# A change to a kernel

A Trainium2 kernel in raw Bass. Each change is traced through the code before it is run; then its result is given, and at the end why.

## The inputs

From the reference program:

~~~python
kernel_name = 'mk_decoder_postln_d2_seqx_r2_b5a53e'
~~~

The reference program's inputs, by name, type and shape:

~~~text
x: float32 [4, 1024, 512]
ctx_1024: float32 [4, 64, 512]
mask_Bx1xS2_if1: int32 [4, 1, 64]
L0_attn_Wq: float32 [512, 512]
L0_attn_Wk: float32 [512, 512]
L0_attn_Wv: float32 [512, 512]
L0_attn_Wo: float32 [512, 512]
L0_xattn_Wq: float32 [512, 512]
L0_xattn_bq: float32 [512]
L0_xattn_Wkv: float32 [512, 1024]
L0_xattn_bkv: float32 [1024]
L0_xattn_Wout: float32 [512, 512]
L0_xattn_bout: float32 [512]
L0_ffn_base_w: float32 [512, 512]
L0_ffn_base_b: float32 [512]
L0_ffn_lora_A: float32 [512, 8]
L0_ffn_lora_B: float32 [8, 8, 512]
L0_ffn_router_w: float32 [8, 512]
L0_ffn_router_b: float32 [8]
L1_attn_qkv_w: float32 [1536, 512]
L1_attn_qkv_b: float32 [1536]
L1_attn_proj_w: float32 [512, 512]
L1_attn_proj_b: float32 [512]
L1_ffn_w1: float32 [2048, 512]
L1_ffn_conv_w: float32 [2048, 1, 3]
L1_ffn_conv_b: float32 [2048]
L1_ffn_w2: float32 [512, 2048]
~~~

## The kernel

This version passes the check below. Parts that the changes do not touch are left out, as marked.

~~~python
from contextlib import ExitStack
import numpy as np
import concourse.bass as bass
from concourse import mybir
F32 = mybir.dt.float32
F32R = mybir.dt.float32r
BF16 = mybir.dt.bfloat16
F16 = mybir.dt.float16
F8 = mybir.dt.float8e4
I32 = mybir.dt.int32
ALU = mybir.AluOpType
ACT = mybir.ActivationFunctionType
AX = mybir.AxisListType
P = 128
B = 4
S = 1024
D = 512
H = 16
HD = D // H
C = D // P
G = P // HD
T = S // P
W = 2
WT = T // W
SK = 64
F = 2048
M = F // P
E8 = 8
SUB = 256
NSUB = S // SUB
DEPTH = 6
LAG = 3
LN_EPS = 1e-5
FLOW_EPS = 1e-6
NEG = -1e30
ROUND = 12582912.0
OFFSET = 1536.0
SCALE = float(HD) ** -0.5
LORA_SCALE = 2.0
STAGE_A, STAGE_B, STAGE_C, STAGE_D, STAGE_E, STAGE_F = range(6)
WEIGHTS = ["a_v", "a_k", "a_q", "a_o", "b_k", "b_v", "b_q", "b_o", "c_w", "d_q", "d_k", "d_v", "d_o"]
SLOTS = 4
SPLIT_ITEMS = [("a_key", 0), ("a_query", 0), ("a_query", 1), ("a_key", 1), ("a_query", 2), ("a_query", 3),
               ("a_query", 4), ("a_key", 2), ("a_query", 5), ("a_query", 6), ("a_key", 3), ("a_query", 7)]
Q_SLOTS = 4
class Ring:
    def __init__(self, nc, banks, filled, freed):
        self.banks, self.filled, self.freed = banks, filled, freed
        self.names, self.taken = [], 0
    def claim(self, pe, name):
        n = len(self.names)
        self.names.append(name)
        if n >= len(self.banks):
            pe.wait_ge(self.freed, n - len(self.banks) + 1)
        return self.banks[n % len(self.banks)]
    def take(self, eng, name):
        n = self.taken
        assert self.names[n] == name, (n, self.names[n], name)
        self.taken += 1
        eng.wait_ge(self.filled, n + 1)
        return self.banks[n % len(self.banks)]
    def count(self, name):
        return self.names.index(name) + 1
def schedule():
    steps = [("weight", i) for i in (1, 2, 0, 3)]
    steps += [("transpose", 0, t) for t in range(WT)] + [("a_key", 0), ("a_query", 0)]
    steps += [("transpose", 0, t) for t in range(WT, T)] + [("a_query", 1), ("a_key", 1)]
    steps += [("a_value", t) for t in range(WT)] + [("a_query", 2), ("a_max", 0), ("a_query", 3), ("a_shift", 0)]
    ahead = {0: [("a_query", 4)], 1: [("a_key", 2), ("weight", 4)], 2: [("a_query", 5), ("a_query", 6)],
             3: [("a_key", 3)], 4: [("a_query", 7), ("weight", 5)]}
    for n in range(W * C):
        steps += ahead.get(n, [])
        if n + 1 < W * C:
            steps.append(("a_max", n + 1))
        else:
            steps.append(("a_out", 0))
        steps.append(("a_attend", n))
        if n + 1 < W * C:
            steps.append(("a_shift", n + 1))
    steps += [("transpose", 1, t) for t in range(WT)]
    steps += [("weight", 6), ("b_load",), ("a_out", 1), ("b_context",), ("weight", 7), ("weight", 8), ("weight", 9),
              ("b_query", 0)]
    steps += [("transpose", 1, t) for t in range(WT, T)]
    steps += [("bias", 1, 0), ("bias", 1, 1), ("b_max", 0), ("b_query", 1), ("weight", 10), ("b_shift", 0), ("b_attend", 0), ("b_max", 1),
              ("b_out", 0), ("b_shift", 1), ("b_attend", 1)]
    steps += [("transpose", 2, t) for t in range(WT)]
    steps += [("c_load",), ("c_route", 0), ("b_out", 1), ("weight", 11), ("c_gate", 0)]
    steps += [("transpose", 2, t) for t in range(WT, T)]
    steps += [("bias", 2, 0), ("bias", 2, 1), ("c_route", 1), ("c_out", 0), ("c_gate", 1), ("d_load",), ("c_out", 1), ("weight", 12)]
    steps += [("transpose", 3, t) for t in range(WT)] + [("d_project", 0)]
    steps += [("transpose", 3, t) for t in range(WT, T)] + [("bias", 3, 0), ("bias", 3, 1), ("d_project", 1)]
    steps += [("d_turn", 0), ("d_turn", 1), ("d_turn", 2), ("d_sums",), ("d_total", 0), ("d_total", 1), ("d_turn", 3),
              ("d_spread", 0), ("d_total", 2), ("d_turn", 4), ("d_spread", 1), ("d_total", 3), ("d_turn", 5), ("d_spread", 2),
              ("d_turn", 6), ("d_spread", 3), ("d_turn", 7), ("d_sums2",), ("d_source", 0), ("d_source", 1), ("d_weigh", 0),
              ("d_weigh", 1), ("d_kv",)]
    for w in range(W):
        steps += [("d_attend", w, g) for g in range(C)] + [("d_out", w)]
        if w == 0:
            steps += [("transpose", 4, t) for t in range(WT)] + [("e_score", 0)]
    steps += [("transpose", 4, t) for t in range(WT, T)]
    steps += [("e_score", 1), ("e_out", 0), ("f_quantise", 0), ("e_out", 1)]
    at = {}
    for s in range(NSUB):
        last = s == NSUB - 1
        later = [(0, ("f_absmax", s, 0)), (4, ("f_absmax", s, 1)), (6, ("f_abs", s)), (8, ("f_scale", s)),
                 (30, ("f_out", s, 0)), (31, ("f_out", s, 1)), (33, ("f_norm", s, 0)), (34, ("f_norm", s, 1))]
        later += [(8 if last else 8 + 2 * i, ("f_times", s, i)) for i in range(M // 2)]
        later += [(11 + 4 * k, ("f_quant", s, k)) for k in range(4)]
        later += [(16 + 4 * k + t, ("f_part", s, t, k)) for k in range(4) for t in range(2)]
        for offset, step in later:
            at.setdefault(M * (s + 1) + offset, []).append(step)
    at.setdefault(5, []).append(("f_quantise", 1))
    for n in range(NSUB * M):
        steps += [("f_hidden", *divmod(n, M))] + at.pop(n, [])
    steps.append(("f_tail",))
    for n in sorted(at):
        steps += at[n]
    return steps
def prologue(nc, ctx, dram, sb, banks):
    def sem(name):
        return ctx.enter_context(nc.semaphore(name))
    loaded, w_loaded, summed, rows, total, unit, cast, tern, ternp, colsum, zeroed = (sem(n) for n in (
        "constants_loaded", "ffn_weights_loaded", "abs_summed", "abs_rows", "abs_total", "weight_unit", "constants_cast",
        "ternary_made", "ternary_part", "column_sums", "zeroed"))
    w1f, w2f = sb["w1f"], sb["w2f"]
    with nc.Block() as block:
        @block.sync
        def _(sp):
            for c in range(C):
                sp.dma_start(w1f[:, c, :], dram["w1"].rearrange("(c p) n -> c p n", p=P)[c]).then_inc(w_loaded, 16)
            for c in range(C):
                sp.dma_start(w2f[:, 4 * c:4 * c + 4, :],
                             dram["w2"].rearrange("(c m p) n -> c p m n", p=P, m=4)[c]).then_inc(w_loaded, 16)
            for name, dst in (("c_ident", sb["ident"]), ("c_blocks", sb["blocks"]), ("c_pairs", sb["pair_ones"]),
                              ("cw", sb["conv_w"]), ("cb", sb["conv_b"]), ("c_sel", sb["sel_f"])):
                sp.dma_start(dst[:], dram[name]).then_inc(loaded, 16)
            sp.dma_start(sb["mask_f"][:], dram["c_masks"]).then_inc(loaded, 16)
        @block.gpsimd
        def _(pool):
            nc.gpsimd.memset(sb["ones"][:], 1.0).then_inc(zeroed, 1)
            nc.gpsimd.memset(sb["half_pow"][:], -0.5).then_inc(zeroed, 1)
            nc.gpsimd.memset(sb["ones16"][:], 1.0).then_inc(zeroed, 1)
            nc.gpsimd.memset(sb["row_ones"][:], 1.0).then_inc(zeroed, 1)
            nc.gpsimd.memset(sb["off16"][:], -OFFSET / P).then_inc(zeroed, 1)
            nc.gpsimd.memset(sb["ctx_rows"][:], 0.0).then_inc(zeroed, 1)
            nc.gpsimd.memset(sb["offset_col"][:], OFFSET).then_inc(zeroed, 1)
            nc.gpsimd.memset(sb["flow_eps"][:], FLOW_EPS).then_inc(zeroed, 1)
            for i in range(2):
                nc.gpsimd.memset(sb["shift_rows"][:, i, :].bitcast(F32), 0.0).then_inc(zeroed, 1)
        @block.scalar
        def _(act):
            act.wait_ge(w_loaded, 16 * 2 * C)
            for i, w in enumerate((w1f, w2f)):
                src = w[:].rearrange("p a n -> p (a n)")
                for c in range(C):
                    if i + c:
                        act.wait_ge(summed, i * C + c)
                    nc.scalar.activation(sb["abs_scratch"][:], src[:, c * 2048:(c + 1) * 2048], ACT.Abs,
                                         accum_out=sb["abs_sum"][:, i * C + c:i * C + c + 1]).then_inc(summed, 1)
            act.wait_ge(loaded, 16 * 7)
            nc.scalar.copy(sb["sel_a"][:], sb["sel_f"][:]).then_inc(cast, 1)
            nc.scalar.copy(sb["ident16"][:], sb["ident"][:]).then_inc(cast, 1)
            nc.scalar.copy(sb["masks"][:], sb["mask_f"][:]).then_inc(cast, 1)
        @block.vector
        def _(dve):
            dve.wait_ge(summed, 2 * C)
            nc.vector.tensor_reduce(sb["abs_row"][:], sb["abs_sum"][:].rearrange("p (i c) -> p i c", i=2),
                                    AX.X, ALU.add).then_inc(rows, 1)
            dve.wait_ge(total, 1)
            nc.vector.tensor_scalar(sb["unit"][:], banks[0][:, 0:2], 1.0 / (D * F), 1e-5, ALU.mult, ALU.max)\
                .then_inc(unit, 1)
            dve.wait_ge(unit, 1)
            nc.vector.reciprocal(sb["unit_inv"][:], sb["unit"][:]).then_inc(unit, 1)
            dve.wait_ge(unit, 2)
            nc.vector.tensor_scalar(sb["unit127"][:], sb["unit"][:], 1.0 / 127.0, None, ALU.mult).then_inc(unit, 1)
            n = 0
            for i, (w, dst) in enumerate(((w1f, sb["w1"]), (w2f, sb["w2"]))):
                src, dst = (x[:].rearrange("p a n -> p (a n)") for x in (w, dst))
                for c in range(C):
                    a, b = c * 2048, (c + 1) * 2048
                    up = sb["tern_up"]
                    inv = sb["unit_inv"][:, i:i + 1]
                    if n:
                        dve.wait_ge(tern, n)
                    nc.vector.tensor_scalar(up[:], src[:, a:b], inv, 0.5, ALU.mult, ALU.is_gt).then_inc(ternp, 1)
                    nc.vector.tensor_scalar(src[:, a:b], src[:, a:b], inv, -0.5, ALU.mult, ALU.is_lt).then_inc(ternp, 1)
                    n += 1
                    dve.wait_ge(ternp, 2 * n)
                    nc.vector.tensor_tensor(dst[:, a:b], up[:], src[:, a:b], ALU.subtract, saturate=False).then_inc(tern, 1)
            dve.wait_ge(colsum, 1)
            nc.vector.tensor_copy(sb["col_sum"][:], banks[1]).then_inc(unit, 1)
        @block.tensor
        def _(pe):
            pe.wait_ge(rows, 1)
            pe.wait_ge(zeroed, 10)
            nc.tensor.matmul(banks[0][:, 0:2], sb["ones"][:], sb["abs_row"][:], start=True, stop=True)\
                .then_inc(total, 1)
            pe.wait_ge(tern, 2 * C)
            for m in range(M):
                last = nc.tensor.matmul(banks[1], sb["ones16"][:], sb["w2"][:, m, :], start=(m == 0), stop=(m == M - 1))
            last.then_inc(colsum, 1)
def sequence(nc, b, dram, sb, banks, sems, last_stage):
    steps = [s for s in schedule() if s[0] == "weight" or (s[0][0] in "abcdef"[:last_stage + 1] and s[0] != "bias") or
             (s[0] in ("transpose", "bias") and s[1] <= last_stage)]
    if last_stage < STAGE_F:
        steps = [s for s in steps if s[0] != "weight" or s[1] < {0: 4, 1: 8, 2: 9, 3: 13, 4: 13}[last_stage]]
    q = sems
    act_ring = Ring(nc, banks[0:3], q["act_ring_filled"], q["act_ring_freed"])
    dve_ring = Ring(nc, banks[3:6], q["dve_ring_filled"], q["dve_ring_freed"])
    heads_out, heads_sum = banks[6], banks[7]
    x, xT, ident, ones = sb["x"], sb["xT"], sb["ident"], sb["ones"]
    mask_q, mask_k = sb["masks"][:, 0, :], sb["masks"][:, 1, :]
    weights = {name: sb["weights"][:, i % SLOTS] for i, name in enumerate(WEIGHTS)}
    last_use = {"a_k": ("a_key", C - 1), "a_v": ("a_value", WT - 1), "a_q": ("a_query", W * C - 1),
                "a_o": ("a_out", T - 1), "b_k": ("b_key", C - 1), "b_v": ("b_value",), "b_q": ("b_query", 1, C - 1),
                "b_o": ("b_out", T - 1), "c_w": ("c_out", T - 1), "d_q": ("d_q", 1, C - 1), "d_k": ("d_k", 1, C - 1),
                "d_v": ("d_v", T - 1)}
    def ring_of(name):
        return dve_ring if name in dve_ring.names else act_ring
    def taken(eng, name):
        ring = ring_of(name)
        eng.wait_ge(ring.freed, ring.count(name))
    def written(eng, name):
        ring = ring_of(name)
        eng.wait_ge(ring.filled, ring.count(name))
    def xT_ready(eng, stage, t):
        taken(eng, ("transpose", stage, t))
    def weight_ready(eng, name):
        i = WEIGHTS.index(name)
        eng.wait_ge(q[f"weight_loaded{i % SLOTS}"], 16 * (i // SLOTS + 1))
    def split_moved(eng, name):
        item = SPLIT_ITEMS.index(name)
        eng.wait_ge(q[f"split_moved{item % 2}"], 256 * (item // 2 + 1))
    def heads(c):
        return slice(c * P, (c + 1) * P)
    def tokens(w):
        return slice(w * D, (w + 1) * D)
    def scale_hidden(engine, eng, s, i):
        taken(eng, ("f_scale", s))
        y = sb["f_y"][:, s % 2, 2 * i:2 * i + 2, :]
        if s == NSUB - 1 and i == 0:
            eng.wait_ge(q["f_scaled"], M // 2 * s)
        engine.tensor_tensor(y, y, sb["f_s2b"][:, None, :].broadcast_to([P, 2, SUB]), ALU.mult).then_inc(q["f_scaled"], 1)
    def b_attended(eng, n):
        w, g = divmod(n, C)
        if g % 2:
            written(eng, ("b_values", w, g))
        else:
            eng.wait_ge(q["attended"], 4 * W * C + n // 2 + 1)
    with nc.Block() as block:
        @block.tensor
        def _(pe):
            mm = nc.tensor.matmul
            def project(bank, weight, g, rhs, n):
                for c in range(C):
                    last = mm(bank[:, 0:n], weights[weight][:, c, heads(g)], rhs(c), start=(c == 0), stop=(c == C - 1))
                return last
            def rows(bank, lhsT, weight, stop=True):
                for c in range(C):
                    last = mm(bank, lhsT(c), weights[weight][:, c, :], start=(c == 0), stop=(stop and c == C - 1))
                return last
            def out_rows(stage, w, weight):
                weight_ready(pe, weight)
                for t in range(WT):
                    bank = dve_ring.claim(pe, (f"{'abcdef'[stage]}_out", w * WT + t))
                    rows(bank, lambda c: sb["mixed"][:, w, c, heads(t)], weight).then_inc(dve_ring.filled, 1)
            def attend_a(n, c):
                g = n // W
                taken(pe, ("a_score", n, c, G - 1))
                if c == 0 and n > 0:
                    pe.wait_ge(q["mixed_ready"], n)
                for j in range(G):
                    p = sb["exp"][:, (4 * c + j) % 8, 0:D - P * c]
                    r = slice(HD * j, HD * j + HD)
                    mm(heads_out[r, P * c:D], sb["a_v"][:, c, g * P + HD * j:g * P + HD * (j + 1)], p,
                       start=(c == 0), stop=(c == 3))
                    last = mm(heads_sum[r, P * c:D], ones[:, 0:HD], p, start=(c == 0), stop=(c == 3))
                last.then_inc(q["attended"], 1)
            def d_compact(bank, i, src, w):
                for g in range(C):
                    last = mm(bank[HD * g:HD * g + HD, :], sb["d_thin"][:, i, g, :], src[:, g, tokens(w)],
                              start=True, stop=True)
                last.then_inc(dve_ring.filled, 1)
            for step in steps:
# ... lines 285 to 356 left out
                elif kind == "b_context":
# ... lines 358 to 363 left out
                    rows(dve_ring.claim(pe, ("b_value",)), lambda c: sb["ctxT"][:, c, :], "b_v")\
                        .then_inc(dve_ring.filled, 1)
                elif kind == "b_query":
                    w, = arg
                    weight_ready(pe, "b_q")
                    xT_ready(pe, 1, WT * w + WT - 1)
                    for g in range(C):
                        project(act_ring.claim(pe, ("b_query", w, g)), "b_q", g, lambda c: xT[:, c, tokens(w)], D)\
                            .then_inc(act_ring.filled, 1)
                elif kind == "b_max":
                    w, = arg
                    taken(pe, ("b_query", w, C - 1))
                    pe.wait_ge(q["b_mask_ready"], 3)
                    pe.wait_ge(q["b_sel_ready"], 1)
                    for t in range(WT):
                        for half in range(2):
                            bank = dve_ring.claim(pe, ("b_max", w, t, half))
                            mm(bank, sb["row_ones"][:], sb["b_mask_row"][:], start=True, stop=False)
                            for i in range(2):
# ... lines 383 to 385 left out
                            last.then_inc(dve_ring.filled, 1)
                elif kind == "b_shift":
                    w, = arg
                    pe.wait_ge(q["b_max_ready"], w + 1)
# ... lines 390 to 392 left out
                    last.then_inc(dve_ring.filled, 1)
                elif kind == "b_attend":
                    w, = arg
                    def attend_b(g):
# ... lines 397 to 410 left out
                        last.then_inc(dve_ring.filled if g % 2 else q["attended"], 1)
                    taken(pe, ("b_shift", w))
                    taken(pe, ("b_value",))
                    for g in range(C):
# ... lines 415 to 422 left out
                    attend_b(C - 1)
                elif kind == "b_out":
                    w, = arg
                    pe.wait_ge(q["mixed_ready"], W * C + C // 2 * (w + 1))
                    taken(pe, ("b_values", w, C - 1))
                    out_rows(STAGE_B, w, "b_o")
                elif kind == "c_route":
                    w, = arg
                    if w == 0:
# ... lines 432 to 438 left out
                    last.then_inc(dve_ring.filled, 1)
                elif kind == "c_gate":
                    w, = arg
                    pe.wait_ge(q["c_gated"], w + 1)
# ... lines 443 to 445 left out
                    last.then_inc(act_ring.filled, 1)
                elif kind == "c_out":
                    w, = arg
                    weight_ready(pe, "c_w")
                    for t in range(WT):
                        bank = dve_ring.claim(pe, ("c_out", WT * w + t))
                        rows(bank, lambda c: xT[:, c, heads(WT * w + t)], "c_w", stop=False)
                        if t == 0:
                            taken(pe, ("c_gate", w))
                            pe.wait_ge(q["c_pad"], 2)
                        mm(bank, sb["c_gmT"][:, heads(t)], sb["c_lb"][:], start=False, stop=True)\
                            .then_inc(dve_ring.filled, 1)
# ... lines 458 to 608 left out
        def _(act):
            run, copy = nc.scalar.activation, nc.scalar.copy
            def split_source(name):
                item = SPLIT_ITEMS.index(name)
                bank = act_ring.take(act, name)
                if item >= 2:
                    act.wait_ge(q["split_done"], 2 * (item - 1))
                copy(sb["kq"][:, item % 2, :], bank).then_inc(act_ring.freed, 1)
            def silu(n):
                s, m = divmod(n, M)
                i = n % DEPTH
                act.wait_ge(q["f_conv_done"], n + 2)
                if s >= 2 and m % 4 == 0:
                    act.wait_ge(q["f_hq_ready"], 4 * (s - 2) + m // 4 + 1)
                run(sb["f_y"][:, s % 2, m:m + 2, :], sb["f_a"][:, i:i + 2, :], ACT.Silu).then_inc(q["f_silu_done"], 1)
            for step in steps:
# ... lines 625 to 644 left out
                elif kind == "b_context":
# ... lines 646 to 648 left out
                    for g in range(C):
                        bank = act_ring.take(act, ("b_key", g))
                        for j in range(G):
                            r = slice(HD * j, HD * j + HD)
                            last = run(sb["b_k"][r, g, SK * j:SK * j + SK], bank[r, 0:SK], ACT.Identity,
                                       bias=sb["b_bias"][r, C + g:C + g + 1])
                        last.then_inc(act_ring.freed, 1)
                elif kind == "b_query":
                    w, = arg
                    for g in range(C):
                        run(sb["b_q"][:, g, tokens(w)], act_ring.take(act, ("b_query", w, g)), ACT.Identity,
                            bias=sb["b_bias"][:, g:g + 1]).then_inc(act_ring.freed, 1)
                elif kind == "b_attend":
                    w, = arg
                    if w == 0:
                        act.wait_ge(q["b_mask_ready"], 3)
                    for g in range(C):
                        for a in range(2):
# ... lines 667 to 670 left out
                            run(sb["b_exp"][:, (2 * g + a) % 4, :], bank, ACT.Exp, scale=SCALE,
                                bias=sb["b_mask_col"][:]).then_inc(act_ring.freed, 1)
                elif kind == "c_gate":
                    w, = arg
                    copy(sb["c_gmT"][:], act_ring.take(act, step)).then_inc(act_ring.freed, 1)
                elif kind == "c_route":
                    w, = arg
                    act.wait_ge(q["c_logits_ready"], w + 1)
                    run(sb["c_e"][:], sb["c_lg"][:], ACT.Exp).then_inc(q["c_exp_ready"], 1)
                elif kind == "d_project":
# ... lines 681 to 683 left out
                    for i, name in enumerate(("d_q", "d_k")):
                        dst = (sb["d_qT"], sb["d_kT"])[i]
                        for g in range(C):
                            run(dst[:, g, tokens(w)], act_ring.take(act, (name, w, g)), ACT.Sigmoid,
                                bias=sb["d_bias"][:, C * i + g:C * i + g + 1],
                                accum_out=sb["d_sum"][:, 1 - i, w, g:g + 1]).then_inc(act_ring.freed, 1)
                elif kind == "d_turn":
# ... lines 691 to 699 left out
                elif kind == "d_attend":
# ... lines 701 to 703 left out
                    if n >= 4:
                        taken(act, ("d_attend", 0, n - 4))
                    run(sb["d_inv"][:, n % 4, :], bank, ACT.Sigmoid, bias=sb["d_sink_const"][:, g:g + 1])\
                        .then_inc(act_ring.freed, 1)
                elif kind == "e_score":
# ... lines 709 to 726 left out
                elif kind == "f_hidden":
# ... lines 728 to 734 left out
                    run(sb["f_a"][:, i, :], g[:, 1:SUB + 1], ACT.Identity, scale=sb["conv_w"][:, m, 1:2],
                        bias=sb["conv_b"][:, m:m + 1]).then_inc(q["f_tap_done"], 1)
                    run(sb["f_z"][:, i, :], g[:, 0:SUB], ACT.Copy, scale=sb["conv_w"][:, m, 0:1]).then_inc(q["f_tap_done"], 1)
                    if n >= LAG and n % 2 == 1:
# ... lines 739 to 743 left out
                elif kind == "f_quant":
# ... lines 745 to 748 left out
                    run(sb["f_hq"][:, s % 2, 4 * k:4 * k + 4, :], sb["f_y"][:, s % 2, 4 * k:4 * k + 4, :], ACT.Identity,
                        bias=sb["offset_col"][:]).then_inc(q["f_hq_ready"], 1)
        @block.vector
        def _(dve):
            v = nc.vector
            done = [0]
            def link(ins):
                done[0] += 1
                ins.then_inc(q["dve_step"], 1)
                dve.wait_ge(q["dve_step"], done[0])
            def step_of(ins):
                done[0] += 1
                ins.then_inc(q["dve_step"], 1)
                return done[0]
            def add_and_stats(stage, t, residual):
                if stage == STAGE_F:
                    dve.wait_ge(q["f_out_filled"], t + 1)
                    residual(t, banks[6 + t % 2]).then_inc(q["f_out_taken"], 1)
                    dve.wait_ge(q["f_out_taken"], t + 1)
                else:
                    bank = dve_ring.take(dve, (f"{'abcdef'[stage]}_out", t))
                    residual(t, bank).then_inc(dve_ring.freed, 1)
                    dve.wait_ge(dve_ring.freed, dve_ring.taken)
                link(v.bn_stats(sb["bn"][:, t, :], x[:, t, :]))
                v.bn_aggr(sb["stats"][:, t, :], sb["bn"][:, t, :]).then_inc(q["stats_ready"], 1)
            def normalise(stage, t):
                dve.wait_ge(q["rstd_ready"], 2 * (stage * T + t + 1))
                v.tensor_scalar(x[:, t, :], x[:, t, :], sb["stats"][:, t, 0:1], sb["rstd"][:, t:t + 1],
                                ALU.subtract, ALU.mult).then_inc(q["x_normed"], 1)
            def layer_norm(stage, tiles, residual):
                for i, t in enumerate(tiles):
                    add_and_stats(stage, t, residual)
                    if i:
                        normalise(stage, tiles[i - 1])
                normalise(stage, tiles[-1])
            def add_rows(stage):
                def residual(t, bank):
                    if stage in (STAGE_B, STAGE_C, STAGE_D):
                        dve.wait_ge(q["bias_added"], (stage - 1) * T + t + 1)
                    return v.tensor_tensor(x[:, t, :], bank, x[:, t, :], ALU.add)
                return residual
            def window(w):
                return range(WT * w, WT * w + WT)
            def eps_weights(sums, out, blocks):
                link(v.scalar_tensor_tensor(sb["d_tot"][:], sums[:, 0, :], FLOW_EPS, sums[:, 1, :], ALU.add, ALU.add))
                v.tensor_tensor(out, blocks, sb["d_tot"][:, :, None].broadcast_to([P, *out.shape[1:]]), ALU.mult)\
                    .then_inc(q["d_weights_ready"], 1)
            blocks = sb["blocks"][:, None, :].broadcast_to([P, C, P])
            thin_blocks = sb["blocks"][:].rearrange("p (r k) -> p r k", k=4)[:, None, :, 0].broadcast_to([P, C, HD])
            def last_tap(n):
                m, i = n % M, n % DEPTH
                dve.wait_ge(q["f_tap_done"], 2 * n + 1)
                v.scalar_tensor_tensor(sb["f_a"][:, i, :], sb["f_g"][:, i, 2:SUB + 2], sb["conv_w"][:, m, 2:3],
                                       sb["f_a"][:, i, :], ALU.mult, ALU.add).then_inc(q["f_tap2_done"], 1)
            for step in steps:
# ... lines 804 to 826 left out
                elif kind == "b_context":
# ... lines 828 to 834 left out
                    for i in range(2):
# ... lines 836 to 839 left out
                        last.then_inc(dve_ring.freed if i else q["b_mask_ready"], 1)
                elif kind == "b_max":
                    w, = arg
                    for t in range(WT):
                        for half in range(2):
                            bank = dve_ring.take(dve, ("b_max", w, t, half))
                            if w == 1 and t + half == 0:
                                taken(dve, ("b_shift", 0))
                            v.tensor_reduce(sb["b_neg_max"][:, t, 8 * half:8 * half + 8],
                                            bank.rearrange("p (h k) -> p h k", h=8), AX.X, ALU.max, negate=True)\
                                .then_inc(dve_ring.freed, 1)
                    dve.wait_ge(dve_ring.freed, dve_ring.taken)
                    v.scalar_tensor_tensor(sb["b_neg_max"][:], sb["b_neg_max"][:], -0.1 * NEG, sb["b_neg_max"][:],
                                           ALU.is_lt, ALU.mult).then_inc(q["b_max_ready"], 1)
                elif kind == "b_shift":
                    w, = arg
                    v.tensor_copy(sb["shift_rows"][0:H, w, :], dve_ring.take(dve, step)[0:H, :])\
                        .then_inc(dve_ring.freed, 1)
                elif kind == "b_attend":
                    w, = arg
                    for g in range(C):
# ... lines 861 to 875 left out
                        v.tensor_tensor(sb["mixed"][:, w, g, :], out, sb["recip"][:], ALU.mult)\
                            .then_inc(dve_ring.freed if odd else q["mixed_ready"], 1)
                elif kind == "b_out":
                    layer_norm(STAGE_B, window(arg[0]), add_rows(STAGE_B))
                elif kind == "c_route":
                    w, = arg
                    bank = dve_ring.take(dve, step)[:, 0:16 * WT].rearrange("p (t k) -> p t k", t=WT)
                    lg, mid, red, mx = sb["c_lg"], sb["c_mid"], sb["c_red"], sb["c_mx"]
                    if w == 0:
                        dve.wait_ge(q["c_loaded"], 16 * 5)
                        dve.wait_ge(q["c_pad"], 2)
                    link(v.tensor_tensor(lg[:], bank[:, :, 0:E8], sb["c_rb"][:, None, :].broadcast_to([P, WT, E8]), ALU.add))
                    v.tensor_scalar(mid[:], bank[:, :, E8:16], LORA_SCALE, None, ALU.mult).then_inc(dve_ring.freed, 1)
# ... lines 889 to 896 left out
                    if w == 1:
                        written(dve, ("c_gate", 0))
                    for t in range(WT):
                        last = v.tensor_tensor(sb["c_gm"][:, t, 0:64].rearrange("p (e r) -> p e r", e=E8),
                                               sb["c_gate16"][:, t, :, None].broadcast_to([P, E8, E8]),
                                               mid[:, t, None, :].broadcast_to([P, E8, E8]), ALU.mult)
                    last.then_inc(q["c_gated"], 1)
                elif kind == "c_out":
                    layer_norm(STAGE_C, window(arg[0]), add_rows(STAGE_C))
                elif kind == "d_project":
# ... lines 907 to 990 left out
                    dve.wait_ge(q["e_exp_ready"], w + 1)
                    link(v.tensor_reduce(sb["e_r"][:, w, :], sb["e_p"][:, w, :, 0:SK], AX.X, ALU.add))
                    link(v.reciprocal(sb["e_r"][:, w, :], sb["e_r"][:, w, :]))
                elif kind == "e_out":
                    w, = arg
                    layer_norm(STAGE_E, window(w), lambda t, bank: v.scalar_tensor_tensor(
                        x[:, t, :], bank, sb["e_r"][:, w, t % WT:t % WT + 1], x[:, t, :], ALU.mult, ALU.add))
                elif kind == "f_quantise":
                    w, = arg
                    am, sc = sb["f_ax"][:, w, :], sb["f_sx"][:]
                    dve.wait_ge(q["x_normed"], STAGE_E * T + WT * (w + 1))
                    link(v.tensor_reduce(am, x[:, WT * w:WT * w + WT, :], AX.X, ALU.max, apply_absolute_value=True))
                    link(v.tensor_scalar(am, am, 1e-5, None, ALU.max))
                    link(v.reciprocal(sc, am))
                    link(v.tensor_scalar(sc, sc, 127.0, None, ALU.mult))
                    v.tensor_scalar(am, am, sb["unit127"][:, 0:1], None, ALU.mult).then_inc(q["f_unit_ready"], 1)
                    for t in range(WT):
                        if WT * w + t > 0:
                            dve.wait_ge(q["f_xq_ready"], WT * w + t)
                        link(v.tensor_scalar(sb["f_tmp"][:], x[:, WT * w + t, :], sc[:, t:t + 1], ROUND, ALU.mult, ALU.add))
                        if WT * w + t >= 2:
                            written(dve, ("f_turn", WT * w + t - 2))
                        v.tensor_scalar(sb["f_xq"][:, t % 2, :], sb["f_tmp"][:], -ROUND, None, ALU.add)\
                            .then_inc(q["f_xq_ready"], 1)
                elif kind == "f_hidden":
                    s, m = arg
                    n = M * s + m
                    if m == 0 and s < W:
                        dve.wait_ge(q["f_pad"], 4)
                        taken(dve, ("f_unit", s))
                    bank = dve_ring.take(dve, step)
                    if n >= DEPTH:
                        dve.wait_ge(q["f_tap_done"], 2 * (n - DEPTH + 1))
                        dve.wait_ge(q["f_tap2_done"], n - DEPTH + 1)
                    v.tensor_tensor(sb["f_g"][:, n % DEPTH, :], bank[:, 0:SUB + 2],
                                    sb["f_unit"][:, SUB * s:SUB * s + SUB + 2], ALU.mult).then_inc(dve_ring.freed, 1)
                    if n > 0:
                        last_tap(n - 1)
                elif kind == "f_tail":
                    last_tap(NSUB * M - 1)
                elif kind == "f_absmax":
                    s, half = arg
                    dve.wait_ge(q["f_silu_done"], M // 2 * s + M // 4 * (half + 1))
                    if half == 0 and s > 0:
                        taken(dve, ("f_abs", s - 1))
                    y = sb["f_y"][:, s % 2, M // 2 * half:M // 2 * (half + 1), :]
                    v.tensor_reduce(sb["f_am"][:, half, :], y.rearrange("p m n -> p n m"), AX.X, ALU.max,
                                    apply_absolute_value=True).then_inc(q["f_absmax_ready"], 1)
                    if half == 1:
                        dve.wait_ge(q["f_absmax_ready"], 3 * s + 2)
                        v.tensor_tensor(sb["f_am"][:, 0, :], sb["f_am"][:, 0, :], sb["f_am"][:, 1, :], ALU.max)\
                            .then_inc(q["f_absmax_ready"], 1)
                elif kind == "f_abs":
                    s, = arg
                    bank = dve_ring.take(dve, step)
                    am, sc = sb["f_ah"], sb["f_sh"]
                    link(v.tensor_reduce(am[:], bank[:, 0:SUB].rearrange("p (i n) -> p i n", i=2), AX.X, ALU.max))
                    v.tensor_scalar(am[:], am[:], 1e-5, None, ALU.max).then_inc(dve_ring.freed, 1)
                    dve.wait_ge(dve_ring.freed, dve_ring.taken)
                    link(v.reciprocal(sc[:], am[:]))
                    link(v.tensor_scalar(sc[:], sc[:], 127.0, None, ALU.mult))
                    link(v.tensor_scalar(sb["f_uh"][:, s % 2, :], am[:], sb["unit127"][:, 1:2], None, ALU.mult))
                    written(dve, ("f_scale", s - 1) if s else ("f_unit", 1))
                    for i in range(2):
                        v.tensor_scalar(sb["f_diag"][:, i, :], ident[:], sc[:, i:i + 1], None, ALU.mult)\
                            .then_inc(q["f_diag_ready"], 1)
                elif kind == "f_times":
                    s, i = arg
                    if s == NSUB - 1:
                        scale_hidden(nc.vector, dve, s, i)
                elif kind == "f_out":
                    s, t = arg
                    add_and_stats(STAGE_F, 2 * s + t, lambda t, bank: v.scalar_tensor_tensor(
                        x[:, t, :], bank, sb["f_uh"][:, s % 2, t % 2:t % 2 + 1], x[:, t, :], ALU.mult, ALU.add))
                elif kind == "f_norm":
                    normalise(STAGE_F, 2 * arg[0] + arg[1])
        @block.gpsimd
        def _(pool):
            g_ = nc.gpsimd
            def rstd(stage, tiles):
                for t in tiles:
                    n = stage * T + t
                    pool.wait_ge(q["stats_ready"], n + 1)
                    g_.tensor_scalar(sb["var"][:, t:t + 1], sb["stats"][:, t, 1:2], LN_EPS, None, ALU.add)\
                        .then_inc(q["rstd_ready"], 1)
                    pool.wait_ge(q["rstd_ready"], 2 * n + 1)
                    g_.tensor_tensor(sb["rstd"][:, t:t + 1], sb["var"][:, t:t + 1], sb["half_pow"][:], ALU.pow)\
                        .then_inc(q["rstd_ready"], 1)
            def split(name):
                item = SPLIT_ITEMS.index(name)
                taken(pool, name)
                if item >= 2:
                    pool.wait_ge(q[f"split_moved{item % 2}"], 256 * (item // 2))
                hi, lo = (sb["parts"][:, item % 2, i, :] for i in range(2))
                g_.tensor_copy(hi, sb["kq"][:, item % 2, :]).then_inc(q["split_done"], 1)
                pool.wait_ge(q["split_done"], 2 * item + 1)
                g_.tensor_tensor(lo, sb["kq"][:, item % 2, :], hi.bitcast(F32), ALU.subtract)\
                    .then_inc(q["split_done"], 1)
            def add_first_tap(n):
                pool.wait_ge(q["f_tap_done"], 2 * n + 2)
                pool.wait_ge(q["f_tap2_done"], n + 1)
                a = sb["f_a"][:, n % DEPTH, :]
                g_.tensor_tensor(a, a, sb["f_z"][:, n % DEPTH, :], ALU.add).then_inc(q["f_conv_done"], 1)
            for step in steps:
                kind, *arg = step
                if kind == "bias":
                    stage, w = arg
                    pool.wait_ge(q[f"{'abcd'[stage]}_loaded"], 16 * {1: 7, 2: 5, 3: 4}[stage])
                    for t in range(WT * w, WT * w + WT):
                        taken(pool, ("transpose", stage, t))
                        g_.tensor_tensor(x[:, t, :], x[:, t, :], sb[f"{'abcd'[stage]}_bias_o"][:], ALU.add)\
                            .then_inc(q["bias_added"], 1)
                elif kind == "a_key":
                    split(step)
                elif kind == "a_query":
                    split(step)
                elif kind == "b_load":
                    pool.wait_ge(q["attended"], 4 * W * C)
                    for name in ("b_k", "b_v", "b_mask_row"):
                        g_.memset(sb[name][:], 0.0).then_inc(q["b_zeroed"], 1)
                elif kind == "c_load":
                    pool.wait_ge(q["x_normed"], T)
                    g_.memset(sb["c_gm"][:], 0.0).then_inc(q["c_pad"], 1)
                    pool.wait_ge(q["c_pad"], 1)
                    g_.memset(sb["c_lb"][64:P, :], 0.0).then_inc(q["c_pad"], 1)
                elif kind in ("a_out", "b_out", "c_out", "d_out", "e_out"):
                    rstd("abcde".index(kind[0]), range(WT * arg[0], WT * arg[0] + WT))
                elif kind == "f_quantise":
                    w, = arg
                    pool.wait_ge(q["f_unit_ready"], w + 1)
                    if w == 1:
                        written(pool, ("f_unit", 0))
                    for t in range(WT):
                        g_.tensor_scalar(sb["f_diag"][:, t, :], ident[:], sb["f_ax"][:, w, t:t + 1], None, ALU.mult)\
                            .then_inc(q["f_diag_ready"], 1)
                elif kind == "f_hidden":
                    if arg != [0, 0]:
                        add_first_tap(M * arg[0] + arg[1] - 1)
                elif kind == "f_tail":
                    add_first_tap(NSUB * M - 1)
                elif kind == "f_times":
                    s, i = arg
                    if s < NSUB - 1:
                        scale_hidden(nc.gpsimd, pool, s, i)
                elif kind == "f_out":
                    rstd(STAGE_F, (2 * arg[0] + arg[1],))
                if step == ("d_out", 0):
                    written(pool, ("d_kv", C - 1))
                    g_.memset(sb["e_p"][:], 0.0).then_inc(q["e_pad"], 1)
                if step == ("f_quantise", 0):
                    pool.wait_ge(q["x_normed"], STAGE_D * T + T)
                    g_.memset(sb["f_xqT"][:, :, 0:1], 0.0).then_inc(q["f_pad"], 1)
                    g_.memset(sb["f_xqT"][:, :, S + 1:S + 2], 0.0).then_inc(q["f_pad"], 1)
                    g_.memset(sb["f_unit"][:, 0:1], 0.0).then_inc(q["f_pad"], 1)
                    g_.memset(sb["f_unit"][:, S + 1:S + 2], 0.0).then_inc(q["f_pad"], 1)
        @block.sync
        def _(sp):
            def load(dst, src, done):
                sp.dma_start(dst, src).then_inc(q[done], 16)
            for h in range(2):
                load(x[:, WT * h:WT * h + WT, :], dram["x"][b].rearrange("(h t p) n -> h p t n", p=P, h=2)[h], f"x_loaded{h}")
            for h in range(2):
                load(sb["ctxT"][:, :, SK * h:SK * h + SK], dram["ctxT"][b].rearrange("(c p) k -> p c k", p=P), "ctx_loaded")
            load(sb["ctx_rows"][0:SK, :], dram["ctx"][b], "ctx_loaded")
            def move(name):
                item = SPLIT_ITEMS.index(name)
                kind, n = name
                key = kind == "a_key"
                sp.wait_ge(q["split_done"], 2 * item + 2)
                if key and n >= 2:
                    sp.wait_ge(q["attended"], 4 * W * (n - 1))
                elif not key and n >= Q_SLOTS:
                    sp.wait_ge(q["attended"], 4 * (n - Q_SLOTS + 1))
                for j in range(G):
                    dst = sb["k_split"][:, n % 2, j, :] if key else sb["q_split"][:, n % Q_SLOTS, j, :]
                    for r in range(4):
                        part = sb["parts"][HD * j:HD * j + HD, item % 2, (r % 2) if key else r // 2, :]
                        load(dst[HD * r:HD * r + HD, :].bitcast(F32), part.bitcast(F32), f"split_moved{item % 2}")
            for step in steps:
                kind, *arg = step
                if kind == "weight":
                    i, = arg
                    if i >= SLOTS:
                        written(sp, last_use[WEIGHTS[i - SLOTS]])
                    load(sb["weights"][:, i % SLOTS], dram[WEIGHTS[i]].rearrange("(c p) n -> p c n", p=P),
                         f"weight_loaded{i % SLOTS}")
                elif kind == "a_key":
                    move(step)
                elif kind == "a_query":
                    move(step)
                elif kind == "b_load":
                    sp.wait_ge(q["attended"], 4 * W * C)
                    load(sb["b_bias"][:], dram["b_bias"], "b_loaded")
                    load(sb["sel_b_f"][:], dram["c_sel_b"], "b_loaded")
                    load(sb["b_bias_v"][:], dram["b_bv"].to_broadcast([P, D]), "b_loaded")
                    load(sb["b_bias_o"][:], dram["b_bo"].to_broadcast([P, D]), "b_loaded")
                    load(sb["b_mask_row_i"][0:1, :], dram["mask_row"][b], "b_loaded")
                    for h in range(2):
                        load(sb["b_mask_col_i"][SK * h:SK * h + SK, :], dram["mask_col"][b], "b_loaded")
                elif kind == "c_load":
                    sp.wait_ge(q["x_normed"], T)
                    load(sb["c_rl"][:, :, 0:E8], dram["c_router"].rearrange("(c p) n -> p c n", p=P), "c_loaded")
                    load(sb["c_rl"][:, :, E8:16], dram["c_lora_a"].rearrange("(c p) n -> p c n", p=P), "c_loaded")
                    load(sb["c_lb"][0:64, :], dram["c_lora_b"], "c_loaded")
                    load(sb["c_rb"][:], dram["c_rb"].to_broadcast([P, E8]), "c_loaded")
                    load(sb["c_bias_o"][:], dram["c_bo"].to_broadcast([P, D]), "c_loaded")
                elif kind == "d_load":
                    sp.wait_ge(q["x_normed"], 2 * T)
                    load(sb["d_bias"][:], dram["d_bias"], "d_loaded")
                    load(sb["d_sel"][:], dram["c_sel_d"], "d_loaded")
                    load(sb["d_bias_v"][:], dram["d_bv"].to_broadcast([P, D]), "d_loaded")
                    load(sb["d_bias_o"][:], dram["d_bo"].to_broadcast([P, D]), "d_loaded")
                elif kind == "f_norm" and arg[1] == 1:
                    s, _ = arg
                    sp.wait_ge(q["x_normed"], STAGE_F * T + 2 * s + 2)
                    sp.dma_start(dram["out"][b].rearrange("(s t p) n -> s p t n", p=P, t=2)[s],
                                 x[:, 2 * s:2 * s + 2, :]).then_inc(q["stored"], 16)
            if last_stage < STAGE_F:
                sp.wait_ge(q["x_normed"], (last_stage + 1) * T)
                sp.dma_start(dram["out"][b].rearrange("(t p) n -> p t n", p=P), x[:]).then_inc(q["stored"], 16)
            sp.wait_ge(q["stored"], 16 * NSUB if last_stage == STAGE_F else 16)
def place(nc):
    sb = {}
    at = [nc.sbuf_base + (-nc.sbuf_base) % 32]
    size = {F32: 4, F32R: 4, I32: 4, BF16: 2, F16: 2, F8: 1}
    def put(name, shape, dtype=F32):
        n = int(np.prod(shape)) * size[dtype]
        sb[name] = nc.alloc_sbuf_tensor_at(name, [P, *shape], dtype, offset=at[0])
        at[0] += n + (-n) % 32
    put("w1", [C, F], F8)
    put("w2", [M, D], F8)
    put("ident", [P])
    put("ident16", [P], BF16)
    put("masks", [2, P], BF16)
    put("row_ones", [P], BF16)
    put("ones", [P])
    put("ones16", [P], F16)
    put("off16", [P], F16)
    put("blocks", [P])
    put("pair_ones", [64])
    put("col_sum", [D], F16)
    put("sel_a", [G, P], F32R)
    put("conv_w", [M, 3])
    put("conv_b", [M])
    for name, shape in (("abs_sum", [2 * C]), ("abs_row", [2]), ("unit", [2]), ("unit_inv", [2]), ("unit127", [2]),
                        ("half_pow", [1]), ("offset_col", [1]), ("flow_eps", [2])):
        put(name, shape)
    put("x", [T, D])
    put("xT", [C, S])
    put("mixed", [W, C, D])
    put("recip", [D])
# ... lines 1242 to 1269 left out
    def again(start, limit, *entries):
        at[0] = start
        for entry in entries:
            put(*entry)
        assert at[0] <= limit, (entries[0][0], at[0] - limit)
# ... lines 1275 to 1289 left out
SEMAPHORES = (
# ... lines 1291 to 1293 left out
    "stats_ready", "rstd_ready", "x_normed", "bias_added", "dve_step", "b_zeroed", "b_sel_ready", "b_mask_ready", "b_max_ready",
    "c_pad", "c_logits_ready", "c_exp_ready", "c_gated", "d_weights_ready", "d_inverse_ready", "d_logits_ready", "d_e_ready", "d_v_weighed",
    "e_pad", "e_exp_ready", "f_pad", "f_xq_ready", "f_diag_ready", "f_unit_ready", "f_tap_done", "f_tap2_done", "f_conv_done", "f_silu_done",
    "f_absmax_ready", "f_scaled", "f_hq_ready", "f_out_filled", "f_out_taken", "stored")
def program(nc, dram, last_stage=STAGE_F):
    with ExitStack() as ctx:
        psum = ctx.enter_context(nc.psum_tensor("psum", [P, 8, D], F32))
        banks = [psum[:, i, :] for i in range(8)]
        sb = place(nc)
        prologue(nc, ctx, dram, sb, banks)
        sems = {name: ctx.enter_context(nc.semaphore(name)) for name in SEMAPHORES}
        with nc.Fori(0, B) as b:
            sequence(nc, b, dram, sb, banks, sems, last_stage)
            for s in sems.values():
                nc.sync.sem_clear(s)
            nc.all_engine_barrier()
# ... lines 1310 to 1328 left out
def layout(inputs):
# ... lines 1330 to 1333 left out
    out = {
        "x": a["x"], "ctx": a["ctx_1024"], "ctxT": a["ctx_1024"].transpose(0, 2, 1),
        "mask_row": np.tile(a["mask_Bx1xS2_if1"], (1, 1, 8)), "mask_col": a["mask_Bx1xS2_if1"].transpose(0, 2, 1),
# ... lines 1337 to 1350 left out
def kernel(**inputs):
    import concourse.bacc as bacc
    from concourse.bass_utils import run_bass_kernel_spmd
    nc = bacc.Bacc("TRN2", target_bir_lowering=False, num_devices=1)
    arrays = layout(inputs)
    dram = {name: nc.dram_tensor(f"in_{name}", a.shape, mybir.dt.from_np(a.dtype), kind="ExternalInput").ap()
            for name, a in arrays.items()}
    dram["out"] = nc.dram_tensor("out", (B, S, D), F32, kind="ExternalOutput").ap()
    program(nc, dram)
    result = run_bass_kernel_spmd(nc, [{f"in_{name}": a for name, a in arrays.items()}], core_ids=[0])
    return result.results[0]["out"]
~~~

## The check

Each version is built for the chip and then run in the instruction-level simulator with its race detector on. The run must end, and the outputs must be finite and agree with the reference within bounds. A version can fail by a data race, a semaphore race, a deadlock, NaN or inf, wrong values, a read of memory that it has not written, or a refusal by the build. The simulator fills memory that was never written with NaN and refuses most reads of bytes that still belong to an earlier tile. The race detector takes semaphore waits and drains, with what follows from them, as order. Queue order serves between TensorE's matmuls and transposes, except in the row-tile case below; on another engine it does not order a compute instruction's write after an earlier compute instruction's read, whatever the distance. It also counts as data races, when nothing orders them, two engines on one PSUM bank and 32-partition quadrant, reads included; two matmuls from different row tiles of one tiling mode into one bank and quadrant; and two Pool instructions in which different Q7 cores both read or both write the same 16 partitions, the cores being counted from each operand's start partition. A wait on an engine's compute instruction covers its earlier compute instructions. Most reads of SBUF or PSUM bytes last written under another tensor's name are refused, padding included.

## Change 1, to the kernel above

~~~diff
--- before.py
+++ after.py
@@ -81,12 +81,12 @@
     steps += [("weight", 6), ("b_load",), ("a_out", 1), ("b_context",), ("weight", 7), ("weight", 8), ("weight", 9),
               ("b_query", 0)]
     steps += [("transpose", 1, t) for t in range(WT, T)]
-    steps += [("bias", 1, 0), ("bias", 1, 1), ("b_max", 0), ("b_query", 1), ("weight", 10), ("b_shift", 0), ("b_attend", 0), ("b_max", 1),
-              ("b_out", 0), ("b_shift", 1), ("b_attend", 1)]
-    steps += [("transpose", 2, t) for t in range(WT)]
-    steps += [("c_load",), ("c_route", 0), ("b_out", 1), ("weight", 11), ("c_gate", 0)]
+    steps += [("bias", 1, 0), ("bias", 1, 1), ("b_max", 0), ("b_query", 1), ("weight", 10), ("b_shift", 0), ("b_max", 1),
+              ("b_attend", 0), ("b_shift", 1), ("b_attend", 1), ("b_out", 0), ("c_load",), ("b_out", 1), ("weight", 11)]
+    steps += [("transpose", 2, t) for t in range(WT)] + [("c_route", 0)]
     steps += [("transpose", 2, t) for t in range(WT, T)]
-    steps += [("bias", 2, 0), ("bias", 2, 1), ("c_route", 1), ("c_out", 0), ("c_gate", 1), ("d_load",), ("c_out", 1), ("weight", 12)]
+    steps += [("bias", 2, 0), ("bias", 2, 1), ("c_gate", 0), ("c_route", 1), ("c_out", 0), ("c_gate", 1), ("d_load",),
+              ("c_out", 1), ("weight", 12)]
     steps += [("transpose", 3, t) for t in range(WT)] + [("d_project", 0)]
     steps += [("transpose", 3, t) for t in range(WT, T)] + [("bias", 3, 0), ("bias", 3, 1), ("d_project", 1)]
     steps += [("d_turn", 0), ("d_turn", 1), ("d_turn", 2), ("d_sums",), ("d_total", 0), ("d_total", 1), ("d_turn", 3),
@@ -1113,6 +1113,7 @@
                     g_.memset(sb["c_gm"][:], 0.0).then_inc(q["c_pad"], 1)
                     pool.wait_ge(q["c_pad"], 1)
                     g_.memset(sb["c_lb"][64:P, :], 0.0).then_inc(q["c_pad"], 1)
+                    pool.wait_ge(q["c_pad"], 2)
                 elif kind in ("a_out", "b_out", "c_out", "d_out", "e_out"):
                     rstd("abcde".index(kind[0]), range(WT * arg[0], WT * arg[0] + WT))
                 elif kind == "f_quantise":
~~~

### Trace

1. The hunks.
   - `schedule()`: `b_max 1` moves ahead of `b_attend 0`, and `b_out 0` moves behind `b_attend 1`. `c_load`, `b_out 1` and `weight 11` move ahead of the stage 2 transposes. `c_route 0` follows transposes 0..3, and `c_gate 0` follows transposes 4..7 and `bias 2`. Touched: both rings, `b_neg_max`, `shift_rows`, `recip`, `heads_out`, `c_gm`, `xT`.
   - Pool `c_load`: `pool.wait_ge(q["c_pad"], 2)` is added after the second memset.

2. Ring names. PE appends names in step order; ACT and DVE take them from the same list. The new DVE ring order is b_max 0 (8 claims), b_shift 0, b_max 1 (8), b_values(0,1), (0,3), b_shift 1, b_values(1,1), (1,3), b_out 0..7, apart from any claims in left-out lines. The printed takes follow the same order, so the `take` assertion holds for them.

3. Does `b_max 1` stall before `b_attend 0`? PE needs `taken(pe, ("b_query", 1, 3))`. ACT reaches `b_query 1` before `b_attend 0`, so those frees come. The eight claims use three banks, and DVE frees each bank immediately after `b_shift 0`, with no need of an attention result. There is no cycle.

4. Is `b_neg_max` overwritten early? DVE executes `taken(dve, ("b_shift", 0))` before the first reduce of w=1. That copy waited on the filled b_shift 0 bank, and PE's b_shift 0 had waited for `b_max_ready` 1. Both PE's read and the preceding in-place DVE write are therefore finished. PE b_shift 1 waits for 2. `shift_rows` uses slot w, so the copies do not collide.

5. `b_attend 0` and `b_attend 1` now have only b_shift 1 between them. Previously `b_out 0` also separated them, so is `recip` rewritten for (1,0) while the multiply of (0,3) reads it? The body is left out in part. PE's printed `taken(pe, ("b_shift", w))` for w=1 waits for the increment of DVE's b_shift 1 copy, which follows that multiply on DVE. A wait on an engine's compute instruction covers its earlier compute instructions. DVE at (1,0) needs attended = 32+2+1 = 35 through `b_attended`-style ordering, or at least PE's new result, produced after that wait. The same wait covers the (0,2) read of `heads_out`, so reuse of banks 6 and 7 is ordered too.

6. `b_out 0` waits for `mixed_ready` 8+2=10 and b_values(0,3); both precede it. `mixed` is indexed by w, so window 1 never overwrites window 0. `b_out 1` waits for 12. The increments of `stats_ready`, `rstd_ready` and `x_normed` remain in tile order 0..7.

7. SP's sequence remains weight 10, c_load, weight 11, d_load. Weight 11 waits for b_out 7 and weight 10 for b_query(1,3); both are issued by PE independently of those loads. The `c_load` wait `x_normed >= 8` is unchanged, so DMA reuse of memory starts under the same condition.

8. Pool's sequence is also unchanged: bias 1, b_out 0, c_load, b_out 1, bias 2. Formerly DVE's c_route 0 waited for c_pad 2 before b_out 1, thereby ordering the memset ahead of rstd. That ordering is now gone. `c_lb[64:P]` starts at partition 64, so its core split can differ from that of a full 128-partition rstd instruction. The Trainium skill's GPSIMD page says consecutive Pool instructions are no barrier between cores. Is the pair exposed? The two increments make c_pad exactly 2, and the added wait comes before any rstd of b_out 1. It closes this hazard and cannot block itself.

9. Stage C order. PE fills c_route 0; DVE makes logits; ACT runs Exp at c_route 0, before its later transposes; DVE produces c_gated 1. PE then passes transposes 4..7 and c_gate 0. ACT takes c_gate 0 in the same position. No circular wait appears.

10. `c_gm` for w=1 is written after `written(dve, ("c_gate", 0))`; PE issues c_gate 0 before c_route 1, so the wait can be met. `c_gmT` is rewritten only after c_gate 1 is filled, behind c_out 0 on PE. `c_route 0` comes after transposes of its own window; transposes 4..7 fill other xT columns. Its PE waits in lines 432 to 438 are left out.

11. Bias 2 waits for each stage 2 transpose to be taken before changing x; c_out waits for `bias_added` 8+t+1. The transposes follow b_out 1, whose normalisations need only Pool's rstd, and Pool's c_load before it waits only for stage A. No stall results.

12. The riskiest change is the lost c_route wait between Pool's offset memset and rstd; `pool.wait_ge(q["c_pad"], 2)` closes it. The adjacent attentions are closed by `taken(pe, ("b_shift", w))`. The remaining doubt lies in left-out waits, so a pass is forecast.

Verdict before the run: it passes the check (chance of passing: 88 in 100).

### Result

The version passed the check.

## Why change 1 passed

A near version failed with a data race:

~~~text
RaceCondition: Serialization hazard (Pool instruction with Q7 core 0 writing SBUF partitions 64-79 then Pool instruction with Q7 core 4 writing SBUF partitions 64-79): the earlier instruction is Pool instruction #76 and engine Pool is only synchronized with Pool instructions through #75 when the current instruction issues; two Q7 cores both reading, or both writing, the same 16 SBUF partitions at the same time can corrupt data and hang the Pool engine (seen on trn2 hardware). Make the Pool engine wait for the earlier instruction's completion before it issues the current one.
Earlier instruction:
[cut]
~~~

From that version to this one:

~~~diff
--- before.py
+++ after.py
@@ -1114,4 +1114,5 @@
                     pool.wait_ge(q["c_pad"], 1)
                     g_.memset(sb["c_lb"][64:P, :], 0.0).then_inc(q["c_pad"], 1)
+                    pool.wait_ge(q["c_pad"], 2)
                 elif kind in ("a_out", "b_out", "c_out", "d_out", "e_out"):
                     rstd("abcde".index(kind[0]), range(WT * arg[0], WT * arg[0] + WT))
~~~

The riskiest point is on Pool. `c_load` clears `sb["c_lb"][64:P, :]`, and the next Pool instruction is the first `rstd` add of `b_out 1`, which writes `sb["var"][:, t:t + 1]` over all partitions. Cores are counted from the operand's start, so core 0 writes partitions 64-79 in the memset and core 4 writes them in the add.

In the kernel before the change, `("c_route", 0)` stood before `("b_out", 1)`. DVE executed `dve.wait_ge(q["c_pad"], 2)` there, before producing the statistics for which Pool's `rstd` waits, so the add was ordered behind the memset through DVE. The new schedule puts `c_route 0` after `b_out 1`, and that path is lost. `pool.wait_ge(q["c_pad"], 2)` restores the order directly.

The near version lacks only that line. Its message names core 0, then core 4, both writing partitions 64-79, with Pool synchronised only through #75. Likely #76 is the `c_lb` memset, since `pool.wait_ge(q["c_pad"], 1)` covers the one before it; the part of the message printed here names no tensor.

The deciding rule comes from the message: two cores both reading, or both writing, the same 16 partitions need a completion wait (or an explicit drain) between the instructions. The Trainium skill's GPSIMD page agrees that consecutive Pool instructions are no barrier between cores. A chip run is not run.

The trace in hindsight. The forecast was right. Step 8 decided it: it found the wait lost with the move of `c_route 0` and the added line that replaces it. The values 10 and 12 for `mixed_ready`, 35 for `attended` and 8+t+1 for `bias_added` recount correctly. Step 5 rests partly on the left-out DVE attention body, step 9 partly on left-out transpose handling, and step 10 on the left-out `c_route` waits. The pass settles these doubts for the simulator's check only.

To carry over. When a schedule move takes a step with a semaphore wait past another engine's work, check which Pool pairs that wait ordered indirectly, above all a Pool write starting at partition 64 followed by one starting at 0.
